# A change to a kernel

A Trainium2 kernel in raw Bass. Each change is traced through the code before it is run; then its result is given, and at the end why.

## The inputs

From the reference program:

~~~python
kernel_name = 'mk_cond_seq_d2_seqx_r2_0f648b'
~~~

The reference program's inputs, by name, type and shape:

~~~text
x: float32 [8, 512, 512]
fside_BxS_0: float32 [8, 512]
cond_1024: float32 [8, 512]
L0_cond_Wq: float32 [512, 512]
L0_cond_bq: float32 [512]
L0_cond_Wk: float32 [512, 512]
L0_cond_bk: float32 [512]
L0_cond_Wv: float32 [512, 512]
L0_cond_bv: float32 [512]
L0_cond_W1: float32 [512, 2048]
L0_cond_b1: float32 [2048]
L0_cond_W2: float32 [2048, 512]
L0_cond_b2: float32 [512]
L0_cond_Wc: float32 [1024, 3072]
L0_cond_bc: float32 [3072]
L0_cond_ln1_g: float32 [512]
L0_cond_ln1_b: float32 [512]
L0_cond_ln2_g: float32 [512]
L0_cond_ln2_b: float32 [512]
L1_cond_norm1_g: float32 [512]
L1_cond_norm1_b: float32 [512]
L1_cond_Wq: float32 [512, 512]
L1_cond_Wk: float32 [512, 512]
L1_cond_Wv: float32 [512, 512]
L1_cond_Wo: float32 [512, 512]
L1_cond_norm2_g: float32 [512]
L1_cond_norm2_b: float32 [512]
L1_cond_W1: float32 [512, 2048]
L1_cond_W2: float32 [2048, 512]
L1_cond_ada_W: float32 [512, 3072]
L1_cond_ada_b: float32 [3072]
~~~

## The kernel

This version passes the check below. Parts that the changes do not touch are left out, as marked.

~~~python
from contextlib import ExitStack
import concourse.bass as bass
import numpy as np
from concourse import mybir
F32 = mybir.dt.float32
F32R = mybir.dt.float32r
ACT = mybir.ActivationFunctionType
ALU = mybir.AluOpType
AX = mybir.AxisListType
B, S, D = 8, 512, 512
P = 128
KC = D // P
TT = S // P
FF = 4 * D
FC = FF // P
H = 16
HD = D // H
HG = P // HD
EPS = 1e-5
SCALE0 = float(D) ** -0.5
SCALE1 = float(HD) ** -0.5
PA, PB, PC, PD = range(4)
TURN_TRANSPOSES = [KC, KC, KC + 3 * H, KC]
W_UNITS = [6, FC, 8, FC]
W_FIRST = [0, 6, 6 + FC, 14 + FC]
def seq(phase, n):
# ... lines 27 to 32 stand in the diff
T_ORDER = [(0, 0), (0, 1), (0, 2), (1, 0), (1, 1)]
for _h in range(H):
    T_ORDER += [x for x in ((_h + 2, 0), (_h + 2, 1), (_h + 1, 2)) if x[0] < H]
T_USE = {x: i for i, x in enumerate(T_ORDER)}
def build(nc, a):
    ctx = ExitStack()
    with ctx:
        def sb(name, shape, dt=F32):
            return ctx.enter_context(nc.sbuf_tensor(name, shape, dt))
        def sem(name):
            return ctx.enter_context(nc.semaphore(name))
        R = sb("pe_operands", [P, 40960], F32R)
# ... lines 45 to 48 left out
        XH, XL = r(32768, KC, S), r(34816, KC, S)
        A_W = [[r(W_SLOT * (2 * w + part), KC, D) for part in range(2)] for w in range(3)]
        A_QH, A_QL, A_KH, A_KL, A_VH, A_VL, A_PH, A_PL = [r(12288 + 2048 * i, 4, 512) for i in range(8)]
# ... lines 52 to 55 left out
        HH = [r(36864 + 1024 * i, 512) for i in range(4)]
        HL = [r(36864 + 1024 * i + 512, 512) for i in range(4)]
        C_W = [[r(W_SLOT * (2 * w + part), KC, D) for part in range(2)] for w in range(4)]
        VS = r(16384, TT, H * 96)
        VSH = VS.rearrange("p t (h c) -> p t h c", c=96)
# ... lines 61 to 64 left out
        PTH = [r(at, TT, S) for at in (27136, 36864)]
        PTL = [r(at, TT, S) for at in (29184, 38912)]
        OTH, OTL = XH, XL
        MM = sb("minus_max_split", [P, 3, TT, 2], F32R)
        ID_R = sb("identity_r", [P, P], F32R)
        F = sb("work", [P, 12288])
        def f(at, *shape):
            ap = F[:, at:at + int(np.prod(shape))]
            return ap if len(shape) == 1 else ap.rearrange("p (a b) -> p a b", b=shape[-1])
        XLN, Y, XRES = f(0, TT, D), f(2048, KC, S), f(4096, TT, D)
        TMP = [f(6144, 512), f(6656, 512)]
        GATE = f(7168, 512)
        A_P = f(7680, TT, S)
        A_VT = [f(9728, 512), f(10240, 512)]
        BV = f(10752, 512)
# ... lines 80 to 90 stand in the diff
        COND_ROWS = F[0:B, 0:1024]
        VEC_ROWS = F[0:104, 1024:1152]
        ID_F = sb("identity", [P, P])
        MINUS_HALF = sb("minus_half", [P, TT])
        COS, SIN = sb("cos", [P, TT, HD]), sb("sin", [P, TT, HD])
        CT = sb("cond_T", [P, 8, B])
        ST_ = sb("silu_T", [P, 4, B])
        SE = sb("silu_exp", [P, 4, B])
        VEC = sb("vectors_T", [P, 104])
        MOD = sb("mod_T", [P, 4, 4, B])
        LN_SCALE = sb("ln_scale", [P, 4, KC, B])
        LN_SHIFT = sb("ln_shift", [P, 4, KC, B])
        STATS = sb("bn_stats", [P, TT, 6])
# ... lines 104 to 114 stand in the diff
            return ap[bass.ds(n, 1)].rearrange("o (t p) d -> p (o t) d", p=P)
        const_ld, vec_done, const_evac, consts = sem("const_loaded"), sem("const_transposed"), sem("const_evacuated"), sem("pool_consts")
        idr_rdy, silu_a = sem("identity_r_ready"), sem("silu_steps")
        modw_ld, modw_done = [sem("mod_weights_0"), sem("mod_weights_1")], sem("mod_products")
        mod_steps, gates_st = sem("mod_steps"), sem("gates_stored")
        gate_evac = sem("gate_evacuated")
        w_ld, w_split = [sem("weights_0"), sem("weights_1")], sem("weights_split")
        xln_ld, ln_v, ln_rstd = sem("ln_input_loaded"), sem("ln_steps"), sem("rstd_ready")
        t_done, t_evac = sem("transposed"), sem("transpose_evacuated")
        y_rdy, xh_rdy, xl_rdy = sem("y_ready"), sem("xh_ready"), sem("xl_ready")
        res_ld, gate_ld, tmp_rdy, res_step, res_done, stored = (
            sem("residual_loaded"), sem("gate_loaded"), sem("branch_ready"), sem("gated"), sem("residual_added"), sem("stored"))
        row_ld = sem("bias_rows_loaded")
        a_qkv, a_qkh, a_evac, a_vhi, a_vlo = sem("a_qkv_done"), sem("a_qk_hi"), sem("a_qkv_evacuated"), sem("a_v_hi"), sem("a_v_lo")
        a_s, a_mx, a_exp, a_pp, a_ppa, a_ppe, a_rs = (sem("a_scores"), sem("a_max"), sem("a_exp"), sem("a_probs_T"),
                                                     sem("a_probs_T_hi"), sem("a_probs_T_lo"), sem("a_row_sum_inv"))
        a_pv = sem("a_attn")
        m_up = {ph: sem(f"up_done_{ph}") for ph in (PB, PD)}
        m_gelu = {ph: sem(f"gelu_{ph}") for ph in (PB, PD)}
        m_hi = {ph: sem(f"hidden_hi_{ph}") for ph in (PB, PD)}
        m_lo = {ph: sem(f"hidden_lo_{ph}") for ph in (PB, PD)}
        m_down = {ph: sem(f"down_done_{ph}") for ph in (PB, PD)}
        b_gelu = sem("b_out_gelu")
# ... lines 138 to 154 stand in the diff
            if not last:
                return phase, n + 1
            return (phase + 1, 0) if phase < PD else None
        def over_sequences(eng, body, phase):
            body(phase, 0, True, False)
            with eng.Fori(1, B - 1) as n:
                body(phase, n, False, False)
            body(phase, B - 1, False, True)
        block = ctx.enter_context(nc.Block())
        @block.sync
        def _(sp):
            sp.dma_start(COND_ROWS[:, 0:512], a["fside"]).then_inc(const_ld, 16)
            sp.dma_start(COND_ROWS[:, 512:1024], a["cond"]).then_inc(const_ld, 16)
            at = 0
            for name in ("bc", "ada_b", "ln1_g", "ln1_b", "ln2_g", "ln2_b", "n1_g", "n1_b", "n2_g", "n2_b", "bq", "bk", "b1"):
                rows = a[name].shape[0] // P
# ... lines 171 to 174 left out
            for g in range(4):
                src = a[("bc", "ada_b")[g // 2]][(0, 3, 2, 5)[g] * D:((0, 3, 2, 5)[g] + 1) * D]
                sp.dma_start(GBIAS[:, g * D:(g + 1) * D], src.partition_broadcast(B)).then_inc(const_ld, 16)
            def load_unit(u):
# ... lines 179 to 182 left out
                if phase in (PA, PC):
                    w = a[(("Wq0", "Wk0", "Wv0"), ("Wq1", "Wk1", "Wv1", "Wo1"))[phase == PC][j // 2]]
                    src = w.rearrange("(k p) n -> p k n", p=P)[:, 2 * (j % 2):2 * (j % 2) + 2, :]
# ... lines 186 to 204 left out
            def load_ln(phase, n):
                if phase > PA:
                    since(sp, stored, 16 * (seq(phase - 1, n) + 1))
                first = isinstance(n, int) and n == 0
# ... lines 209 to 214 left out
                else:
                    sp.wait_ge(t_done, transposes_before(phase, n) - TURN_TRANSPOSES[phase])
                sp.dma_start(XLN, tokens(x_in[phase], n)).then_inc(xln_ld, 16)
            def load_residual(phase, n):
                turn = seq(phase, n)
                since(sp, stored, 16 * turn)
                sp.dma_start(XRES, tokens(x_in[phase], n)).then_inc(res_ld, 16)
                sp.dma_start(GATE, gates_d[phase, bass.ds(n, 1), :].rearrange("o d -> (o d)").partition_broadcast(P)).then_inc(gate_ld, 16)
            sp.wait_ge(modw_done, 12)
            for u in range(2, 6):
                load_unit(u)
            sp.dma_start(XLN, tokens(x_in[PA], 0)).then_inc(xln_ld, 16)
# ... lines 227 to 239 stand in the diff
                if last and phase < PD:
                    for j in range(8 if phase == PB else 2):
                        load_unit(W_FIRST[phase + 1] + j)
                sp.wait_ge(res_done, TT * (seq(phase, n) + 1))
                sp.dma_start(tokens(x_out[phase], n), XRES).then_inc(stored, 16)
                if nxt:
                    load_residual(*nxt)
                if last and phase == PA:
                    sp.dma_start(B2, a["b2"].partition_broadcast(P)).then_inc(row_ld, 16)
            for phase in range(4):
                over_sequences(sp, body, phase)
            sp.wait_ge(stored, 16 * 4 * B)
        @block.gpsimd
        def _(pool):
# ... lines 254 to 261 left out
            def add_residual(phase, n):
                turn = seq(phase, n)
                pool.wait_ge(res_ld, 16 * (turn + 1))
                for t in range(TT):
# ... lines 266 to 270 left out
                    else:
                        pool.wait_ge(tmp_rdy, TT * (turn) + t + 1)
                    pool.tensor_tensor(XRES[:, t], XRES[:, t], TMP[t % 2], ALU.add).then_inc(res_done, 1)
            rstd(0)
            def plain_body(phase, n, first, last):
                nxt = after(phase, n, last)
                if nxt:
                    rstd(seq(*nxt))
                add_residual(phase, n)
            def c_body(phase, n, first, last):
                for u in range(2 * TT):
# ... lines 282 to 308 stand in the diff
        @block.vector
        def _(dve):
            dve.wait_ge(consts, 3)
            dve.tensor_copy(ID_R[:], ID_F[:]).then_inc(idr_rdy, 1)
            dve.wait_ge(vec_done, 1)
            dve.tensor_copy(CT[:], PS[:, 0, 0:64].rearrange("p (k b) -> p k b", b=B)).then_inc(const_evac, 1)
# ... lines 315 to 317 left out
            dve.tensor_scalar(SE[:], SE[:], 1.0, None, ALU.add).then_inc(silu_a, 1)
            dve.wait_ge(silu_a, 2)
            dve.reciprocal(SE[:], SE[:]).then_inc(silu_a, 1)
# ... lines 321 to 345 left out
            for layer in range(2):
                dve.wait_ge(modw_done, 6 * layer + 6)
                for half in range(2):
# ... lines 349 to 351 left out
                    src = PS[:, 1 + layer, 64 * half:64 * half + 64].rearrange("p (v b) -> p v b", b=B)
# ... lines 353 to 445 left out
            def mlp_body(phase, n, first, last):
# ... lines 447 to 471 left out
                for t in range(TT):
                    tmp_free(turn, t)
                    if phase == PB:
                        dve.tensor_tensor(TMP[t % 2], PS[:, t, :], B2, ALU.add).then_inc(tmp_rdy, 1)
                    else:
                        dve.tensor_tensor(TMP[t % 2], PS[:, t, :], GATE, ALU.mult).then_inc(tmp_rdy, 1)
            def c_body(phase, n, first, last):
                turn = seq(phase, n)
                nxt = after(phase, n, last)
                if first:
                    dve.wait_ge(const_ld, 16 * N_CONST)
                    dve.wait_ge(m_down[PB], FC * B)
# ... lines 484 to 495 stand in the diff
                    if u == 0:
                        since(dve, c_oadd, H * n)
                    dve.tensor_tensor(dst, src, COS[:, t].unsqueeze(1).broadcast_to([P, H, HD]), ALU.mult).then_inc(c_rot, 1)
                    dve.tensor_tensor(rot[:, :, 0:HD // 2], src[:, :, 1::2],
                                      SIN[:, t, 0:HD // 2].unsqueeze(1).broadcast_to([P, H, HD // 2]), ALU.mult).then_inc(c_rot, 1)
                    dve.wait_ge(c_rot, 16 * n + 2 * u + 2)
                    dve.tensor_tensor(rot[:, :, HD // 2:HD], src[:, :, 0::2],
                                      SIN[:, t, HD // 2:HD].unsqueeze(1).broadcast_to([P, H, HD // 2]), ALU.mult).then_inc(c_evac, 1)
                def stack(h):
                    i = h % 2
                    dve.wait_ge(t_done, transposes_c(n, h - 2, 1))
                    cols = slice(h * HD, (h + 1) * HD)
                    for x, (src, st, hi2, lo) in enumerate(((QF, QS[i], slice(0, 2), slice(64, 96)), (KF, KS[i], slice(0, 3, 2), slice(32, 64)))):
                        out = st.rearrange("p t (c d) -> p t c d", d=HD)[:, :, hi2, :]
# ... lines 510 to 521 stand in the diff
                    dve.tensor_scalar(MM[:, h % 3, :, 0], MX1[:, h % 3], -1.0, None, ALU.mult).then_inc(c_mm, 1)
                    dve.wait_ge(c_mm, 2 * (H * n + h) + 1)
                    dve.scalar_tensor_tensor(MM[:, h % 3, :, 1], MX1[:, h % 3], -1.0, MM[:, h % 3, :, 0].bitcast(F32),
# ... lines 525 to 572 stand in the diff
                for t in range(TT):
                    dve.wait_ge(c_wo, TT * n + t + 1)
                    tmp_free(turn, t)
                    dve.tensor_tensor(TMP[t % 2], PS[:, t, :], GATE, ALU.mult).then_inc(tmp_rdy, 1)
# ... lines 577 to 579 left out
        def _(act):
            act.wait_ge(const_evac, 1)
            act.activation(SE[:], CT[:, 4:8], ACT.Exp, scale=-1.0).then_inc(silu_a, 1)
            def evacuate_y(phase, n):
                turn = seq(phase, n)
                since(act, xl_rdy, KC * turn)
                for k in range(KC):
                    act.wait_ge(t_done, transposes_before(phase, n) - KC + k + 1)
                    act.activation(Y[:, k], PS[:, 6 + k % 2, :], ACT.Identity,
# ... lines 589 to 597 stand in the diff
            evacuate_y(PA, 0)
            split_x(PA, 0, None)
            def a_body(phase, n, first, last):
                nxt = after(phase, n, last)
                since(act, a_s, TT * n)
                for u in range(2 * KC):
                    hi, vec = ((A_QH, VECQ), (A_KH, VECK))[u // KC]
                    k = u % KC
                    act.wait_ge(a_qkv, 12 * n + u + 1)
                    act.activation(hi[:, k], PS[:, u % 4, :], ACT.Identity, bias=VEC[:, vec + k:vec + k + 1]).then_inc(a_qkh, 1)
                since(act, a_pv, TT * n)
# ... lines 609 to 614 left out
                for s in range(TT):
                    act.wait_ge(a_mx, 8 * n + 2 * s + 2)
                    act.activation(A_P[:, s], PS[:, s, :], ACT.Exp, bias=NB[:, s:s + 1], scale=SCALE0,
                                   accum_out=SM[:, s:s + 1]).then_inc(a_exp, 1)
                for s in range(TT):
                    act.wait_ge(a_pp, TT * n + s + 1)
                    act.activation(A_PH[:, s], PS[:, 4 + s % 2, :], ACT.Identity).then_inc(a_ppa, 1)
                if nxt:
                    split_x(*nxt, (phase, n))
            def mlp_body(phase, n, first, last):
                nxt = after(phase, n, last)
                for j in range(FC):
                    act.wait_ge(m_up[phase], FC * n + j + 1)
# ... lines 628 to 634 stand in the diff
                    since(act, m_down[phase], FC * n + j - 3)
                    act.activation(HH[j % 4], HID[j % 4], ACT.Identity).then_inc(m_hi[phase], 1)
                    if j == 10 and nxt:
                        evacuate_y(*nxt)
                if nxt:
                    split_x(*nxt, (phase, n))
                if phase == PB:
                    for t in range(TT):
                        act.wait_ge(tmp_rdy, TT * seq(phase, n) + t + 1)
                        act.activation(TMP[t % 2], TMP[t % 2], ACT.Gelu).then_inc(b_gelu, 1)
            def c_body(phase, n, first, last):
                nxt = after(phase, n, last)
# ... lines 647 to 655 stand in the diff
                def evacuate_q(h):
                    since(act, c_st, 64 * n + TT * max(h - 2, 0))
                    evacuate(h, 0, 96, QT[h % 3][0:96])
                def evacuate_k(h):
                    evacuate(h, 1, 96, KT[h % 3][0:96])
# ... lines 661 to 710 stand in the diff
        @block.tensor
        def _(pe):
            def product(out, x, w, start, stop):
                (xh, xl), (wh, wl) = x, w
                pe.matmul(out, xh, wh, start=start, stop=False)
                pe.matmul(out, xh, wl, start=False, stop=False)
                return pe.matmul(out, xl, wh, start=False, stop=stop)
            pe.wait_ge(const_ld, 16 * N_CONST)
            pe.wait_ge(consts, 3)
            for k in range(8):
                pe.transpose(PS[:, 0, B * k:B * k + B], COND_ROWS[:, P * k:P * k + P], ID_F[0:B, 0:B])
# ... lines 722 to 724 left out
            for blk in range(12):
# ... lines 726 to 732 left out
                if is_gate:
                    g = 2 * layer + (v > 2)
                    for k in range(kn):
                        mm = pe.matmul(PS[0:B, 3 + g, :], c[:, k, :], w[:, k, :], start=k == 0, stop=k == kn - 1)
                else:
                    at = [x for x in range(6) if x not in ((0, 3), (2, 5))[layer]].index(v)
                    for fc in range(KC):
                        o = PS[:, 1 + layer, 32 * at + B * fc:32 * at + B * fc + B]
                        for k in range(kn):
                            mm = pe.matmul(o, w[:, k, P * fc:P * fc + P], c[:, k, :], start=k == 0, stop=k == kn - 1)
                mm.then_inc(modw_done, 1)
            def transpose_x(phase, n):
                turn = seq(phase, n)
                pe.wait_ge(ln_v, LN_STEPS * (turn + 1))
                for k in range(KC):
                    since(pe, y_rdy, KC * turn + k - 1)
                    for t in range(TT):
                        mm = pe.transpose(PS[:, 6 + k % 2, P * t:P * t + P], XLN[:, t, P * k:P * k + P], ID_F[:])
# ... lines 751 to 753 left out
            def a_body(phase, n, first, last):
# ... lines 755 to 758 left out
                for u in range(2 * KC):
# ... lines 760 to 764 left out
                    wh, wl = A_W[u // KC]
                    for k in range(KC):
                        if u == 0:
                            pe.wait_ge(xl_rdy, KC * turn + k + 1)
                        cols = slice(P * fc, P * fc + P)
                        mm = product(PS[:, u % 4, :], (wh[:, k, cols], wl[:, k, cols]), (XH[:, k], XL[:, k]), k == 0, k == KC - 1)
                    mm.then_inc(a_qkv, 1)
                for t in range(TT):
                    pe.wait_ge(a_evac, 12 * n + 8 + t - 3)
                    wh, wl = A_W[2]
                    for k in range(KC):
                        cols = slice(P * t, P * t + P)
                        mm = product(PS[:, t, :], (XH[:, k, cols], XL[:, k, cols]), (wh[:, k], wl[:, k]), k == 0, k == KC - 1)
                    mm.then_inc(a_qkv, 1)
                for s in range(TT):
                    pe.wait_ge(a_evac, 12 * n + 8 + s + 1)
                    for k in range(KC):
                        cols = slice(P * s, P * s + P)
                        mm = product(PS[:, s, :], (A_QH[:, k, cols], A_QL[:, k, cols]), (A_KH[:, k], A_KL[:, k]), k == 0, k == KC - 1)
# ... lines 784 to 786 left out
                def transpose_p(s):
                    pe.wait_ge(a_exp, TT * n + s + 1)
                    since(pe, a_ppe, TT * n + s - 1)
                    for t in range(TT):
                        mm = pe.transpose(PS[:, 4 + s % 2, P * t:P * t + P], A_P[:, s, P * t:P * t + P], ID_F[:])
                    mm.then_inc(a_pp, 1)
                def attend(s):
                    pe.wait_ge(a_ppe, TT * n + s + 1)
                    if s == 0:
                        pe.wait_ge(a_vlo, TT * n + TT)
                    for t in range(TT):
                        cols = slice(P * t, P * t + P)
                        mm = product(PS[:, s, :], (A_PH[:, s, cols], A_PL[:, s, cols]), (A_VH[:, t], A_VL[:, t]), t == 0, t == TT - 1)
                    mm.then_inc(a_pv, 1)
# ... lines 801 to 806 left out
            def mlp_body(phase, n, first, last):
                turn = seq(phase, n)
                nxt = after(phase, n, last)
                def up(j):
# ... lines 811 to 816 left out
                    for k in range(KC):
                        if j == 0:
                            pe.wait_ge(xl_rdy, KC * turn + k + 1)
                        mm = product(PS[:, 4 + j % 2, :], (wh[:, k], wl[:, k]), (XH[:, k], XL[:, k]), k == 0, k == KC - 1)
                    mm.then_inc(m_up[phase], 1)
                def down(j):
                    pe.wait_ge(m_lo[phase], FC * n + j + 1)
                    _, w = w_chunk(phase, j)
                    for t in range(TT):
                        if j == 0:
                            pe.wait_ge(tmp_rdy, TT * (turn - 1) + t + 1)
                        cols = slice(P * t, P * t + P)
                        mm = product(PS[:, t, :], (HH[j % 4][:, cols], HL[j % 4][:, cols]), w, j == 0, j == FC - 1)
                    mm.then_inc(m_down[phase], 1)
                up(0)
                for j in range(FC):
                    if j + 1 < FC:
# ... lines 834 to 836 left out
                        transpose_x(*nxt)
            def c_body(phase, n, first, last):
                turn = seq(phase, n)
# ... lines 840 to 857 stand in the diff
                    if use < 2:
                        since(pe, y_rdy, KC * (turn + 1))
                    else:
                        pe.wait_ge(t_evac, 48 * n + use - 1)
                    return PS[:, 6 + use % 2, :].bitcast(F32R)
                def transpose_qk(h, what):
# ... lines 864 to 866 left out
                    for t in range(TT):
                        mm = pe.transpose(bank[0:96, P * t:P * t + P], st[:, t], ID_R[:])
                    mm.then_inc(t_done, 1)
                def transpose_m(h):
                    bank = transpose_bank(h, 2)
                    pe.wait_ge(c_mm, 2 * (H * n + h) + 2)
                    for t in range(TT):
                        mm = pe.transpose(bank[0:2, P * t:P * t + P], MM[:, h % 3, t], ID_R[:])
                    mm.then_inc(t_done, 1)
                def scores(h, s):
                    e = TT * h + s
# ... lines 878 to 884 stand in the diff
                def scores_t(h, t):
# ... lines 886 to 891 stand in the diff
                    if t == 0:
                        since(pe, c_oadd, H * n + h)
                    pe.wait_ge(c_pl, 64 * n + TT * h + t + 1)
                    v = VS[:, t, 96 * h:96 * h + 96]
                    pe.matmul(PS[0:96, 5, :], v, PTH[h % 2][:, t], start=t == 0, stop=False)
# ... lines 897 to 952 stand in the diff
    "x": "x", "fside": "fside_BxS_0", "cond": "cond_1024",
    "Wq0": "L0_cond_Wq", "bq": "L0_cond_bq", "Wk0": "L0_cond_Wk", "bk": "L0_cond_bk", "Wv0": "L0_cond_Wv", "bv": "L0_cond_bv",
    "W1_0": "L0_cond_W1", "b1": "L0_cond_b1", "W2_0": "L0_cond_W2", "b2": "L0_cond_b2", "Wc": "L0_cond_Wc", "bc": "L0_cond_bc",
# ... lines 956 to 960 left out
def rope_tables():
    inv = (1.0 / 10000.0 ** (np.arange(0, HD, 2, dtype=np.float32) / np.float32(HD))).astype(np.float32)
    freqs = np.outer(np.arange(S, dtype=np.float32), inv).astype(np.float32)
# ... lines 964 to 977 left out
~~~

## The check

Each version is built for the chip and then run in the instruction-level simulator with its race detector on. The run must end, and the outputs must be finite and agree with the reference within bounds. A version can fail by a data race, a semaphore race, a deadlock, NaN or inf, wrong values, a read of memory that it has not written, or a refusal by the build. The simulator fills memory that was never written with NaN and refuses most reads of bytes that still belong to an earlier tile.

## Change 1, to the kernel above

~~~diff
--- before.py
+++ after.py
@@ -27,6 +27,8 @@
     return n + B * phase
 def transposes_before(phase, n):
     return KC + sum([KC * B, KC * B, (KC + 3 * H) * B][:phase]) + TURN_TRANSPOSES[phase] * n
+QKV_BANK = [4, 5, 2, 3]
+QKV_FREE = [1, 1, 3, 4]
 N_CONST = 21
 LN_STEPS = 14
 MOD_STEPS = 16
@@ -80,11 +82,11 @@
         HID = [f(7680 + 512 * i, 512) for i in range(4)]
         B2 = f(9728, 512)
         KF, QF = XLN, Y
-        PE = [f(7680 + 512 * i, 512) for i in range(3)]
-        DEN = [f(9216, 512), f(9728, 512)]
-        OA = [f(10240, 512), f(10752, 512)]
-        SL, RC = f(11264, 512), f(11776, 512)
-        ROT = [SL, RC]
+        PE = [f(7680 + 512 * i, 512) for i in range(TT)]
+        OA = [f(9728, 512), f(10240, 512)]
+        ROT = [f(10752, 512), f(11264, 512)]
+        SLD = [F[64 * (i % 2):64 * (i % 2) + 64, 10752 + 512 * (i // 2):11264 + 512 * (i // 2)] for i in range(4)]
+        RC = f(11776, 512)
         STAGE = sb("weight_stage", [P, 2, 1024])
         STAGE_W = [F[:, 4096 * i:4096 * (i + 1)] for i in range(2)]
         GROW, GBIAS = F[0:B, 8192:10240], F[0:B, 10240:12288]
@@ -104,11 +106,14 @@
         MV = sb("mean_var", [P, TT, 2])
         VEPS, RSTD = sb("var_eps", [P, TT]), sb("rstd", [P, TT])
         MX, NB, SM, RS = sb("row_max", [P, 4]), sb("minus_scaled_max", [P, 4]), sb("row_sum", [P, 4]), sb("row_sum_inv", [P, 4])
+        DEN = sb("denominators", [P, 2, HG, S // P])
+        DENI = sb("denominators_inv", [P, 2, HG, S // P])
         MX1 = sb("row_max_heads", [P, 3, TT])
         PS = ctx.enter_context(nc.psum_tensor("psum", [P, 8, 512], F32))
         VECQ, VECK, VECB1 = 80, 84, 88
         x_mid = [nc.dram_tensor(f"x_after_{c}", (B, S, D), F32, kind="Internal").ap() for c in "abc"]
         gates_d = nc.dram_tensor("gates", (4, B, D), F32, kind="Internal").ap()
+        den_d = nc.dram_tensor("denominators_inv_rows", (2, HG, S), F32, kind="Internal").ap()
         x_in = [a["x"], *x_mid]
         x_out = [*x_mid, a["out"]]
         def tokens(ap, n):
@@ -138,17 +143,19 @@
         c_ones, c_qkv, c_rot, c_evac, c_rope, c_vhi = sem("c_ones"), sem("c_qkv_done"), sem("c_rot_steps"), sem("c_qkv_evacuated"), sem("c_rope"), sem("c_v_hi")
         c_stack, c_s, c_max, c_mm, c_st, c_exp = sem("c_stacks"), sem("c_scores"), sem("c_max"), sem("c_minus_max"), sem("c_scores_T"), sem("c_exp")
         c_phd, c_pha, c_pl = sem("c_probs_hi_dve"), sem("c_probs_hi_act"), sem("c_probs_lo")
-        c_o, c_ocp, c_oadd, c_rc, c_on, c_oh, c_ol = (sem("c_attn"), sem("c_attn_copied"), sem("c_attn_summed"), sem("c_denominator_inv"),
-                                                     sem("c_attn_normalised"), sem("c_attn_hi"), sem("c_attn_lo"))
-        c_wo, c_woe = sem("c_out_done"), sem("c_out_evacuated")
+        c_o, c_ocp, c_oadd, c_on, c_oh, c_ol = (sem("c_attn"), sem("c_attn_copied"), sem("c_attn_summed"), sem("c_attn_normalised"), sem("c_attn_hi"), sem("c_attn_lo"))
+        c_wo, c_wok = sem("c_out_done"), sem("c_out_chunk_done")
+        c_den, c_deni, c_denst, c_rcld = (sem("c_denominators_compact"), sem("c_denominators_inverted"),
+                                          sem("c_denominators_inv_stored"), sem("c_denominators_inv_rows"))
         def since(eng, semaphore, value):
             if not isinstance(value, int) or value > 0:
                 eng.wait_ge(semaphore, value)
-        def operand_free(eng, phase, n):
-            if phase < 0:
-                return
-            s, per = [(a_qkv, 12), (m_up[PB], FC), (c_wo, TT), (m_up[PD], FC)][phase]
-            since(eng, s, per * n + per)
+        def operand_free(eng, phase, n, k):
+            if phase == PC and k < KC - 1:
+                since(eng, c_wok, (KC - 1) * n + k + 1)
+            else:
+                s, per = [(a_qkv, 12), (m_up[PB], FC), (c_wo, TT), (m_up[PD], FC)][phase]
+                since(eng, s, per * n + per)
         def transposes_c(n, h, what):
             return transposes_before(PC, n) + (T_USE[h, what] + 1 if h >= 0 else 0)
         def after(phase, n, last):
@@ -227,13 +234,32 @@
             sp.wait_ge(gates_st, 16)
             load_residual(PA, 0)
             sp.dma_start(BV, a["bv"].partition_broadcast(P)).then_inc(row_ld, 16)
+            def denominators(n, h, nxt):
+                g, q = h // HG, h % HG
+                sp.wait_ge(c_ocp, H * n + h + 1)
+                if q == 0:
+                    since(sp, c_deni, KC * n + g - 1)
+                sp.dma_start(DEN[:, g % 2, q, :], SLD[h % 4][32:33, :].rearrange("o (p i) -> (o p) i", i=S // P)).then_inc(c_den, 16)
+                if q == HG - 1:
+                    sp.wait_ge(c_deni, KC * n + g + 1)
+                    sp.dma_start(den_d[g % 2].rearrange("q (p i) -> p q i", i=S // P), DENI[:, g % 2]).then_inc(c_denst, 16)
+                    sp.wait_ge(c_denst, 16 * (KC * n + g + 1))
+                    since(sp, c_on, KC * n + g)
+                    for r_ in range(HG):
+                        sp.dma_start(RC[HD * r_:HD * r_ + HD], den_d[g % 2, r_].partition_broadcast(HD)).then_inc(c_rcld, 16)
             def body(phase, n, first, last):
                 if first and phase in (PB, PD):
                     for j in range(2, 6):
                         load_unit(W_FIRST[phase] + j)
                 nxt = after(phase, n, last)
+                if phase == PC:
+                    for h in range(11):
+                        denominators(n, h, nxt)
                 if nxt:
                     load_ln(*nxt)
+                if phase == PC:
+                    for h in range(11, H):
+                        denominators(n, h, nxt)
                 if first and phase in (PB, PD):
                     for j in range(6, FC):
                         load_unit(W_FIRST[phase] + j)
@@ -282,27 +308,21 @@
                     dst = (QF, KF)[u // TT][:, u % TT]
                     pool.wait_ge(c_evac, 12 * n + u + 1)
                     pool.tensor_tensor(dst, dst, ROT[u % 2], ALU.add).then_inc(c_rope, 1)
-                for h in range(H + 1):
-                    if h >= HG and (h % HG == 1 or h == H):
-                        g = (h - 1) // HG - 1 if h < H else KC - 1
-                        pool.wait_ge(c_rc, KC * n + g + 1)
-                        pool.tensor_tensor(OA[g % 2], OA[g % 2], RC, ALU.mult).then_inc(c_on, 1)
-                    if h < H:
-                        for t in range(TT):
-                            if t < 3:
-                                pool.wait_ge(c_phd, 48 * n + 3 * h + t + 1)
-                            else:
-                                pool.wait_ge(c_pha, H * n + h + 1)
-                            pool.tensor_tensor(PTL[h % 2][:, t], PE[(TT * h + t) % 3], PTH[h % 2][:, t].bitcast(F32),
-                                               ALU.subtract).then_inc(c_pl, 1)
+                def low(g):
+                    pool.wait_ge(c_oh, KC * n + g + 1)
+                    pool.tensor_tensor(OTL[:, g], OA[g % 2], OTH[:, g].bitcast(F32), ALU.subtract).then_inc(c_ol, 1)
+                for h in range(H):
+                    for t in range(TT):
+                        hi_done = c_pha if t % 2 == 0 else c_phd
+                        pool.wait_ge(hi_done, 32 * n + 2 * h + t // 2 + 1)
+                        pool.tensor_tensor(PTL[h % 2][:, t], PE[t], PTH[h % 2][:, t].bitcast(F32), ALU.subtract).then_inc(c_pl, 1)
+                    if h in (7, 11, 15):
+                        low(h // HG - 1)
                     if h == 14:
                         nxt = after(phase, n, last)
                         if nxt:
                             rstd(seq(*nxt))
-                    if h >= HG and (h % HG == 1 or h == H):
-                        g = (h - 1) // HG - 1 if h < H else KC - 1
-                        pool.wait_ge(c_oh, KC * n + g + 1)
-                        pool.tensor_tensor(OTL[:, g], OA[g % 2], OTH[:, g].bitcast(F32), ALU.subtract).then_inc(c_ol, 1)
+                low(KC - 1)
                 add_residual(phase, n)
             for phase in range(4):
                 over_sequences(pool, c_body if phase == PC else plain_body, phase)
@@ -484,12 +504,12 @@
                     for i in range(3):
                         dve.memset(KT[i][96:98].bitcast(F32), 1.0).then_inc(c_ones, 1)
                     for t in range(TT):
-                        dve.memset(VSH[:, t, :, 64:96].bitcast(F32), 1.0).then_inc(c_ones, 1)
+                        dve.memset(VSH[:, t, :, HD:64].bitcast(F32), 1.0).then_inc(c_ones, 1)
                 since(dve, c_on, KC * n)
                 for u in range(2 * TT):
                     t = u % TT
                     dst = (QF, KF)[u // TT][:, t].rearrange("p (h d) -> p h d", d=HD)
-                    src = PS[:, u % 4, :].rearrange("p (h d) -> p h d", d=HD)
+                    src = PS[:, QKV_BANK[t], :].rearrange("p (h d) -> p h d", d=HD)
                     rot = ROT[u % 2].rearrange("p (h d) -> p h d", d=HD)
                     dve.wait_ge(c_qkv, 12 * n + u + 1)
                     since(dve, c_rope, 8 * n + u - 1)
@@ -510,12 +530,12 @@
                         dve.tensor_copy(out, src[:, :, cols].unsqueeze(2).broadcast_to([P, TT, 2, HD])).then_inc(c_stack, 1)
                         dve.wait_ge(c_stack, 4 * (H * n + h) + 2 * x + 1)
                         dve.tensor_tensor(st[:, :, lo], src[:, :, cols], st[:, :, 0:HD].bitcast(F32), ALU.subtract).then_inc(c_stack, 1)
-                def maxima(h):
-                    since(dve, c_mm, 2 * (H * n + max(h - 2, 0)))
-                    for s in range(TT):
-                        e = TT * h + s
-                        dve.wait_ge(c_s, 64 * n + e + 1)
-                        dve.reduce_max(MX1[:, h % 3, s:s + 1], PS[:, e % 2, :], AX.X).then_inc(c_max, 1)
+                def maximum(h, s):
+                    if s == 0:
+                        since(dve, c_mm, 2 * (H * n + max(h - 2, 0)))
+                    e = TT * h + s
+                    dve.wait_ge(c_s, 64 * n + e + 1)
+                    dve.reduce_max(MX1[:, h % 3, s:s + 1], PS[:, e % 2, :], AX.X).then_inc(c_max, 1)
                 def minus_max(h):
                     dve.wait_ge(c_max, 64 * n + TT * h + TT)
                     dve.wait_ge(t_done, transposes_c(n, h - 3, 2))
@@ -525,48 +545,73 @@
                                              ALU.mult, ALU.subtract).then_inc(c_mm, 1)
                 def sum_head(h):
                     g, q = h // HG, h % HG
-                    rows = slice(HD * q, HD * (q + 1))
-                    dve.wait_ge(c_ocp, 2 * (H * n + h) + 2)
                     if q == 0:
                         since(dve, c_ol, KC * n + g - 1)
-                    dve.tensor_tensor(OA[g % 2][rows], PS[0:HD, 5, :], SL[rows], ALU.add).then_inc(c_oadd, 1)
-                    if q == HG - 1:
-                        since(dve, c_on, KC * n + g)
-                        dve.reciprocal(RC, DEN[g % 2]).then_inc(c_rc, 1)
+                    dve.wait_ge(c_ocp, H * n + h + 1)
+                    dve.tensor_tensor(OA[g % 2][HD * q:HD * (q + 1)], PS[64:96, 5, :], SLD[h % 4][0:HD], ALU.add).then_inc(c_oadd, 1)
+                def invert(g):
+                    dve.wait_ge(c_den, 64 * (KC * n + g + 1))
+                    since(dve, c_denst, 16 * (KC * n + g - 1))
+                    dve.reciprocal(DENI[:, g % 2], DEN[:, g % 2]).then_inc(c_deni, 1)
+                def normalise(g):
+                    dve.wait_ge(c_rcld, 64 * (KC * n + g + 1))
+                    dve.wait_ge(c_oadd, H * n + HG * (g + 1))
+                    dve.tensor_tensor(OA[g % 2], OA[g % 2], RC, ALU.mult).then_inc(c_on, 1)
+                def v_low(t):
+                    dve.wait_ge(c_vhi, TT * n + t + 1)
+                    dve.tensor_tensor(VSH[:, t, :, 0:HD], PS[:, QKV_BANK[t], :].rearrange("p (h d) -> p h d", d=HD),
+                                      VSH[:, t, :, 64:96].bitcast(F32), ALU.subtract).then_inc(c_evac, 1)
+                def prob_hi(h, t):
+                    dve.wait_ge(c_exp, 64 * n + TT * h + t + 1)
+                    if t == 1:
+                        since(dve, c_o, H * n + h - 1)
+                    dve.tensor_copy(PTH[h % 2][:, t], PE[t]).then_inc(c_phd, 1)
                 dve.wait_ge(c_rope, 8 * n + 8)
                 stack(0)
+                v_low(0)
                 stack(1)
-                for t in range(TT):
-                    dve.wait_ge(c_vhi, TT * n + t + 1)
-                    dve.tensor_tensor(VSH[:, t, :, HD:2 * HD], PS[:, t, :].rearrange("p (h d) -> p h d", d=HD),
-                                      VSH[:, t, :, 0:HD].bitcast(F32), ALU.subtract).then_inc(c_evac, 1)
-                maxima(0)
+                v_low(1)
+                maximum(0, 0)
+                maximum(0, 1)
+                v_low(2)
+                maximum(0, 2)
+                maximum(0, 3)
                 minus_max(0)
+                v_low(3)
                 stack(2)
-                maxima(1)
-                for h in range(H + 1):
-                    if h + 1 < H:
-                        minus_max(h + 1)
+                for s in range(TT):
+                    maximum(1, s)
+                minus_max(1)
+                for h in range(H + 2):
+                    if h >= 2:
+                        sum_head(h - 2)
+                    if h < H:
+                        prob_hi(h, 1)
+                    if h + 2 < H:
+                        maximum(h + 2, 0)
+                        maximum(h + 2, 1)
+                    if h in (6, 10, 14):
+                        invert((h - 6) // HG)
+                    if h in (7, 11, 15):
+                        normalise((h - 7) // HG)
+                    if h < H:
+                        prob_hi(h, 3)
+                    if h + 2 < H:
+                        maximum(h + 2, 2)
+                        maximum(h + 2, 3)
                     if h + 3 < H:
                         stack(h + 3)
-                    if h < H:
-                        for t in range(3):
-                            e = TT * h + t
-                            dve.wait_ge(c_exp, 64 * n + e + 1)
-                            if t == 0:
-                                since(dve, c_o, H * n + h - 1)
-                            dve.tensor_copy(PTH[h % 2][:, t], PE[e % 3]).then_inc(c_phd, 1)
                     if h + 2 < H:
-                        maxima(h + 2)
-                    if h >= 1:
-                        sum_head(h - 1)
+                        minus_max(h + 2)
                     if h == 14 and nxt:
                         ln_stats(seq(*nxt))
-                    if h == 15 and nxt:
+                    if h == 16 and nxt:
                         ln_norm(seq(*nxt))
+                invert(KC - 1)
                 if last:
                     for j in range(2):
                         split_chunk(PD, j)
+                normalise(KC - 1)
                 if nxt:
                     split_x(seq(*nxt))
                 dve.wait_ge(gate_ld, 16 * (turn + 1))
@@ -589,9 +634,9 @@
                                    scale=LN_SCALE[:, phase, k, bass.ds(n, 1)], bias=LN_SHIFT[:, phase, k, bass.ds(n, 1)]).then_inc(y_rdy, 1)
             def split_x(phase, n, prev):
                 turn = seq(phase, n)
-                if prev:
-                    operand_free(act, *prev)
                 for k in range(KC):
+                    if prev:
+                        operand_free(act, *prev, k)
                     act.wait_ge(y_rdy, KC * turn + k + 1)
                     act.activation(XH[:, k], Y[:, k], ACT.Identity).then_inc(xh_rdy, 1)
             act.wait_ge(mod_steps, MOD_STEPS)
@@ -628,7 +673,6 @@
                     since(act, m_lo[phase], FC * n + j - 3)
                     if first and phase == PD and j == 0:
                         act.wait_ge(c_pl, 64 * B)
-                        act.wait_ge(c_rc, KC * B)
                     bias = VEC[:, VECB1 + j:VECB1 + j + 1] if phase == PB else 0.0
                     act.activation(HID[j % 4], PS[:, 4 + j % 2, :], ACT.Gelu, bias=bias).then_inc(m_gelu[phase], 1)
                     act.wait_ge(m_gelu[phase], FC * n + j + 1)
@@ -647,9 +691,9 @@
                 if first:
                     act.wait_ge(m_down[PB], FC * B)
                 since(act, c_o, H * n)
-                for t in range(TT):
+                def v_hi(t):
                     act.wait_ge(c_qkv, 12 * n + 8 + t + 1)
-                    act.activation(VSH[:, t, :, 0:HD], PS[:, t, :].rearrange("p (h d) -> p h d", d=HD), ACT.Identity).then_inc(c_vhi, 1)
+                    act.activation(VSH[:, t, :, 64:96], PS[:, QKV_BANK[t], :].rearrange("p (h d) -> p h d", d=HD), ACT.Identity).then_inc(c_vhi, 1)
                 def evacuate(h, what, rows, dst):
                     act.wait_ge(t_done, transposes_c(n, h, what))
                     act.activation(dst, PS[0:rows, 6 + T_USE[h, what] % 2, :], ACT.Identity).then_inc(t_evac, 1)
@@ -661,50 +705,59 @@
                 def evacuate_m(h):
                     evacuate(h, 2, 2, QT[h % 3][96:98])
                 def copy_out(h):
-                    g, q = h // HG, h % HG
-                    rows = slice(HD * q, HD * (q + 1))
                     act.wait_ge(c_o, H * n + h + 1)
-                    if q == 0:
-                        since(act, c_rc, KC * n + g - 1)
-                    act.activation(DEN[g % 2][rows], PS[64:96, 5, :], ACT.Identity).then_inc(c_ocp, 1)
                     since(act, c_oadd, H * n + h - 3)
+                    since(act, c_den, 16 * (H * n + h - 3))
                     if h == 0:
                         act.wait_ge(c_rope, 8 * n + 8)
-                    act.activation(SL[rows], PS[HD:2 * HD, 5, :], ACT.Identity).then_inc(c_ocp, 1)
+                    act.activation(SLD[h % 4], PS[0:64, 5, :], ACT.Identity).then_inc(c_ocp, 1)
                 def normalised_hi(g):
                     act.wait_ge(c_on, KC * n + g + 1)
                     act.activation(OTH[:, g], OA[g % 2], ACT.Identity).then_inc(c_oh, 1)
+                def exponential(h, t):
+                    e = TT * h + t
+                    act.wait_ge(c_st, 64 * n + e + 1)
+                    since(act, c_pl, 64 * n + e - 3)
+                    if h == 0 and t == 0 and first:
+                        act.wait_ge(m_lo[PB], FC * B)
+                    act.activation(PE[t], PS[:, 2 + e % 3, :], ACT.Exp, scale=SCALE1).then_inc(c_exp, 1)
+                def prob_hi(h, t):
+                    act.wait_ge(c_exp, 64 * n + TT * h + t + 1)
+                    if t == 0:
+                        since(act, c_o, H * n + h - 1)
+                    act.activation(PTH[h % 2][:, t], PE[t], ACT.Identity).then_inc(c_pha, 1)
+                v_hi(0)
+                v_hi(1)
                 evacuate_q(0)
                 evacuate_k(0)
+                v_hi(2)
+                v_hi(3)
                 evacuate_m(0)
                 evacuate_q(1)
                 evacuate_k(1)
-                for h in range(H + 1):
+                for h in range(H + 2):
                     if h < H:
-                        for t in range(TT):
-                            if t == 0 and h + 2 < H:
-                                evacuate_q(h + 2)
-                            if t == 1 and h + 2 < H:
-                                evacuate_k(h + 2)
-                            if t == 2 and h + 1 < H:
-                                evacuate_m(h + 1)
-                            e = TT * h + t
-                            act.wait_ge(c_st, 64 * n + e + 1)
-                            since(act, c_pl, 64 * n + max(e - 2, 0))
-                            if h == 0 and t == 0 and first:
-                                act.wait_ge(m_lo[PB], FC * B)
-                            act.activation(PE[e % 3], PS[:, 2 + e % 3, :], ACT.Exp, scale=SCALE1).then_inc(c_exp, 1)
-                    if h >= 1:
-                        copy_out(h - 1)
+                        exponential(h, 0)
+                    if h >= 2:
+                        copy_out(h - 2)
                     if h < H:
-                        act.wait_ge(c_exp, 64 * n + TT * h + TT)
-                        since(act, c_o, H * n + h - 1)
-                        act.activation(PTH[h % 2][:, 3], PE[(TT * h + 3) % 3], ACT.Identity).then_inc(c_pha, 1)
-                    if h >= HG and h % HG == 1:
-                        normalised_hi(h // HG - 1)
+                        exponential(h, 1)
+                        prob_hi(h, 0)
+                    if h + 2 < H:
+                        evacuate_q(h + 2)
+                        evacuate_k(h + 2)
+                    if h < H:
+                        exponential(h, 2)
+                        exponential(h, 3)
+                        prob_hi(h, 2)
+                    if h + 1 < H:
+                        evacuate_m(h + 1)
+                    if h in (7, 11, 15):
+                        normalised_hi((h - 7) // HG)
+                if nxt:
+                    evacuate_y(*nxt)
                 normalised_hi(KC - 1)
                 if nxt:
-                    evacuate_y(*nxt)
                     split_x(*nxt, (phase, n))
             for phase in range(4):
                 over_sequences(act, (a_body, mlp_body, c_body, mlp_body)[phase], phase)
@@ -840,18 +893,20 @@
                 nxt = after(phase, n, last)
                 if first:
                     pe.wait_ge(w_split, 2 * W_FIRST[PD])
-                for u in range(3 * TT):
+                def project(u):
                     t = u % TT
                     if u >= 4:
                         pe.wait_ge(c_evac, 12 * n + u - 3)
                     else:
-                        pe.wait_ge(tmp_rdy, TT * (turn - 1) + t + 1)
+                        pe.wait_ge(tmp_rdy, TT * (turn - 1) + QKV_FREE[u])
+                        if first and u < 2:
+                            pe.wait_ge(m_gelu[PB], FC * B)
                     wh, wl = C_W[u // TT]
                     for k in range(KC):
                         if u == 0:
                             pe.wait_ge(xl_rdy, KC * turn + k + 1)
                         cols = slice(P * t, P * t + P)
-                        mm = product(PS[:, t, :], (XH[:, k, cols], XL[:, k, cols]), (wh[:, k], wl[:, k]), k == 0, k == KC - 1)
+                        mm = product(PS[:, QKV_BANK[t], :], (XH[:, k, cols], XL[:, k, cols]), (wh[:, k], wl[:, k]), k == 0, k == KC - 1)
                     mm.then_inc(c_qkv, 1)
                 def transpose_bank(h, what):
                     use = T_USE[h, what]
@@ -878,7 +933,7 @@
                     if s == 0:
                         pe.wait_ge(t_evac, 48 * n + T_USE[h, 1] + 1)
                     if e < 2:
-                        pe.wait_ge(c_evac, 12 * n + 12)
+                        pe.wait_ge(tmp_rdy, TT * turn)
                     else:
                         pe.wait_ge(c_max, 64 * n + e - 1)
                     pe.matmul(PS[:, e % 2, :], QT[h % 3][0:96, P * s:P * s + P], KT[h % 3][0:96], start=True, stop=True).then_inc(c_s, 1)
@@ -886,6 +941,8 @@
                     e = TT * h + t
                     if t == 0:
                         pe.wait_ge(t_evac, 48 * n + T_USE[h, 2] + 1)
+                    if e == 0:
+                        pe.wait_ge(c_evac, 12 * n + 12)
                     since(pe, c_exp, 64 * n + max(e - 2, 0))
                     pe.matmul(PS[:, 2 + e % 3, :], KT[h % 3][0:98, P * t:P * t + P], QT[h % 3][0:98], start=True, stop=True).then_inc(c_st, 1)
                 def attend(h, t):
@@ -897,56 +954,67 @@
                     mm = pe.matmul(PS[0:96, 5, :], v, PTL[h % 2][:, t], start=False, stop=t == TT - 1)
                     if t == TT - 1:
                         mm.then_inc(c_o, 1)
+                for u in range(10):
+                    project(u)
                 if first:
                     pe.wait_ge(c_ones, 7)
                 transpose_qk(0, 0)
                 transpose_qk(0, 1)
-                for s in range(TT):
-                    scores(0, s)
+                project(10)
+                scores(0, 0)
+                scores(0, 1)
+                project(11)
+                scores(0, 2)
+                scores(0, 3)
                 transpose_m(0)
                 transpose_qk(1, 0)
                 transpose_qk(1, 1)
                 for s in range(TT):
                     scores(1, s)
-                for h in range(H):
-                    if h + 2 < H:
+                for h in range(H + 1):
+                    ahead = h + 2 < H
+                    if h < H:
+                        scores_t(h, 0)
+                        scores_t(h, 1)
+                    if ahead:
                         transpose_qk(h + 2, 0)
-                    scores_t(h, 0)
-                    if h + 2 < H:
                         transpose_qk(h + 2, 1)
-                    scores_t(h, 1)
+                    if h < H:
+                        scores_t(h, 2)
+                    if h >= 1:
+                        attend(h - 1, 0)
+                    if ahead:
+                        scores(h + 2, 0)
+                        scores(h + 2, 1)
+                    if h >= 1:
+                        attend(h - 1, 1)
+                    if h < H:
+                        scores_t(h, 3)
+                    if ahead:
+                        scores(h + 2, 2)
                     if h + 1 < H:
                         transpose_m(h + 1)
-                    scores_t(h, 2)
-                    if h + 2 < H:
-                        scores(h + 2, 0)
-                    scores_t(h, 3)
-                    if h + 2 < H:
-                        scores(h + 2, 1)
-                    if h >= 1:
-                        attend(h - 1, 0)
-                        attend(h - 1, 1)
-                    if h + 2 < H:
-                        scores(h + 2, 2)
                     if h >= 1:
                         attend(h - 1, 2)
+                    if ahead:
+                        scores(h + 2, 3)
+                    if h >= 1:
                         attend(h - 1, 3)
-                    if h + 2 < H:
-                        scores(h + 2, 3)
-                for t in range(TT):
-                    attend(H - 1, t)
                 if nxt:
                     pe.wait_ge(t_evac, 48 * n + 48)
                     transpose_x(*nxt)
                 pe.wait_ge(c_exp, 64 * n + 64)
+                pe.wait_ge(c_max, 64 * n + 64)
                 wh, wl = C_W[3]
-                for t in range(TT):
-                    for k in range(KC):
-                        if t == 0:
-                            pe.wait_ge(c_ol, KC * n + k + 1)
+                for k in range(KC):
+                    pe.wait_ge(c_ol, KC * n + k + 1)
+                    for t in range(TT):
                         cols = slice(P * t, P * t + P)
                         mm = product(PS[:, t, :], (OTH[:, k, cols], OTL[:, k, cols]), (wh[:, k], wl[:, k]), k == 0, k == KC - 1)
-                    mm.then_inc(c_wo, 1)
+                        if k == KC - 1:
+                            mm.then_inc(c_wo, 1)
+                        elif t == TT - 1:
+                            mm.then_inc(c_wok, 1)
             for phase in range(4):
                 over_sequences(pe, (a_body, mlp_body, c_body, mlp_body)[phase], phase)
 _INS = {
~~~

### Trace

1. The hunks, in order.
 - `QKV_BANK = [4, 5, 2, 3]` and `QKV_FREE = [1, 1, 3, 4]` are new.
 - PE grows to four tiles. OA and ROT move, and `SLD` packs four 64-partition tiles into the columns of ROT.
 - DEN and DENI are small tensors, with `den_d` in DRAM. `c_wok`, `c_den`, `c_deni`, `c_denst`, `c_rcld` are new. `c_rc` goes.
 - `operand_free` takes k.
 - SP gains `denominators`.
 - Pool loses the normalising multiply.
 - The V layout becomes low, ones, high.
 - DVE and ACT split the high probabilities. Their head loops run to H + 2.
 - TensorE interleaves projections and scores, and the output product becomes k-outer.

2. Work columns: PE covers 7680..9728, OA 9728..10752, ROT 10752..11776, RC 11776..12288. The last ends exactly at the size of F. SLD 0 and 1 share ROT[0] at partitions 0 and 64; SLD 2 and 3 share ROT[1]. No overlap within the head loop.

3. Are banks 4, 5, 2, 3 free for `project(0..3)`? In the first turn banks 4 and 5 were read by Gelu, and `pe.wait_ge(m_gelu[PB], FC * B)` covers them. Later turns follow `tmp_rdy` of the previous turn, behind all DVE sums and hence `c_ocp`; TensorE also waited for `c_exp` 64n+64. Banks 2 and 3 need TMP reads 3 and 4, which are the values in `QKV_FREE`. Units 4..11 wait for `c_evac` 12n+u-3, the evacuation of u-4. These close.

4. Scores use banks 0 and 1, no longer touched by QKV. `pe.wait_ge(tmp_rdy, TT * turn)` covers the previous TMP reads. The first transposed score waits for `c_evac` 12n+12, so banks 2, 3, 4 and 5 have been evacuated. For e=3 the wait is `c_exp` 1, the reader of bank 2 at e=0.

5. Does the start-up deadlock? TensorE issues units 0..9, transposes q0 and k0, unit 10, scores 0 and 1, unit 11, then scores 2 and 3. ACT does V high 0 and 1, q0, k0, V high 2 and 3, m0. DVE does stack 0, V low 0, stack 1, V low 1, two maxima, V low 2, two maxima. Unit 10 precedes V high 2, and score 2 needs only maximum 0. Unit 11 precedes V high 3, so m0 is reachable. No cycle is found here.

6. Probability counts: each engine adds 2 per head, so 32 per turn. Pool waits 32n + 2h + t//2 + 1 on ACT for t 0, 2 and DVE for t 1, 3. PE[t] is rewritten after `c_pl` 64n+e-3; at e=4 that is 1, the subtraction of e=0. PTH[h%2] is rewritten after `c_o` Hn+h-1, which covers head h-2; t=2 and t=3 follow t=0 and t=1 on their engines.

7. Middle trip h=6: ACT `exponential(6, 0)`, then `copy_out(4)`. That needs `c_o` 5, finished in TensorE trip 5. DVE `sum_head(4)` follows `c_ocp` 5, which lets TensorE start `attend(5, 0)`. Last trips: h=17 sums head 15, then `invert(3)`, then `normalise(3)`. ACT evacuates Y before the last `normalised_hi`; `ln_norm` at h=16 and `transpose_x` do not depend on it. Lines 209 to 214 of `load_ln` are left out, so its exact wait is not judged.

8. Output layout: rows 0..31 are V low, 32..63 ones, 64..95 V high. `copy_out` takes rows 0:64 and `sum_head` adds `PS[64:96]` to SLD rows 0:HD. One input is PSUM, so the two-SBUF-input quadrant rule is not met. SLD row 32 is the denominator. DMA and reload use the same (p i) order, so values agree.

9. The SLD source `SLD[h % 4][32:33, :].rearrange("o (p i) -> (o p) i", ...)` merges a one-partition axis with free elements. Is that legal for an SBUF-side DMA? The Trainium skill's DMA page says partitions come from dim 0, which makes this form doubtful, but the Trainium skill does not say how a merged size-one partition axis is lowered. It stays a secondary risk.

10. Group handling on SP: each head's DMA adds 16 to `c_den`. `invert(g)` waits 64*(4n+g+1), all four DMAs of the group, and the next group's first DMA cannot issue before `c_deni`. That total is sound. RC is reloaded after `c_on` 4n+g, and `den_d` slot g%2 is rewritten after `invert(g)`, behind `normalise(g-2)`, which waited for those reloads.

11. Reuse of SLD in `copy_out`: `since(act, c_den, 16 * (H * n + h - 3))`. At n=0, h=4 the value is 16, meant to prove that DMA 0 has finished reading SLD[0]. SP issues DMA 1 after `c_ocp` 2, DMA 2 after 3, DMA 3 after 4, with no wait on `c_den` between them. DMAs 0, 1, 2 and 3 can all be in flight. Can DMA 1's increments supply some of the 16? Yes: each is made of up to 16 engine completions, and the skill's DMA page states that completion is not FIFO per issuing engine and that two in-flight DMAs sharing one semaphore can satisfy an intermediate wait early.

12. Does another wait close it? `copy_out(4)` also waits `c_o` and `c_oadd` 1. `sum_head(0)` waits only `c_ocp`, not the DMA. `invert(0)` sits in DVE trip 6 after `sum_head(4)`, which itself needs `copy_out(4)`, so it cannot precede. For h=5 the value is 32, equally partial. At h=7 the value is 64, the whole group, and is safe. Printed older waits use group totals or one transfer at a time, for instance `stored`; this wait is new in kind.

13. The output product: banks 0 to 3 are free after `c_max` 64n+64 and `c_exp` 64n+64, and each bank holds one group with k inside. `c_wok` adds 3 per turn, at t=3, matching (KC-1)*n+k+1; k=3 uses `c_wo` 4n+4. XH[k] is then reusable.

14. Weighing: bank moves, probability counts and loop order close. The open fault is `c_den`: intermediate values 16 and 32 can be met by different DMAs' increments, with the overwrite of SLD[0] as the consequence. It occurs first at head 4 of the first C turn. A semaphore race report is the likeliest failure; the merged SBUF source pattern is a lesser possibility of refusal, and a detector that treats one queue as ordered would let it through.

Verdict before the run: it fails with a semaphore race (chance of passing: 30 in 100).

### Result

The version was refused by the build.

~~~text
AssertionError: Cannot rearrange SBTensorHandle or PSumTensorHandle across different partitions
  line 276, in _: over_sequences(sp, body, phase)
  line 166, in over_sequences: body(phase, 0, True, False)
  line 257, in body: denominators(n, h, nxt)
  line 242, in denominators: sp.dma_start(DEN[:, g % 2, q, :], SLD[h % 4][32:33, :].rearrange("o (p i) -> (o p) i", i=S // P)).then_inc(c_den, 16)
~~~

## Trying a fix

Step 9 named it: the assertion refuses `"o (p i) -> (o p) i"` on `SLD[h % 4][32:33, :]`, which makes one partition's 512 elements 128 partitions. Here the regrouping moves to DRAM. Step 11's partial `c_den` counts also need row copies ordered one after another.

~~~diff
--- before.py
+++ after.py
@@ -115,4 +115,5 @@
         gates_d = nc.dram_tensor("gates", (4, B, D), F32, kind="Internal").ap()
         den_d = nc.dram_tensor("denominators_inv_rows", (2, HG, S), F32, kind="Internal").ap()
+        den_rows_d = nc.dram_tensor("denominators_rows", (2, HG, S), F32, kind="Internal").ap()
         x_in = [a["x"], *x_mid]
         x_out = [*x_mid, a["out"]]
@@ -146,4 +147,5 @@
         c_o, c_ocp, c_oadd, c_on, c_oh, c_ol = (sem("c_attn"), sem("c_attn_copied"), sem("c_attn_summed"), sem("c_attn_normalised"), sem("c_attn_hi"), sem("c_attn_lo"))
         c_wo, c_wok = sem("c_out_done"), sem("c_out_chunk_done")
+        c_denld = sem("c_denominators_loaded")
         c_den, c_deni, c_denst, c_rcld = (sem("c_denominators_compact"), sem("c_denominators_inverted"),
                                           sem("c_denominators_inv_stored"), sem("c_denominators_inv_rows"))
@@ -240,6 +242,8 @@
                 if q == 0:
                     since(sp, c_deni, KC * n + g - 1)
-                sp.dma_start(DEN[:, g % 2, q, :], SLD[h % 4][32:33, :].rearrange("o (p i) -> (o p) i", i=S // P)).then_inc(c_den, 16)
+                sp.dma_start(den_rows_d[g % 2, q:q + 1, :], SLD[h % 4][32:33, :]).then_inc(c_den, 16)
+                sp.wait_ge(c_den, 16 * (H * n + h + 1))
                 if q == HG - 1:
+                    sp.dma_start(DEN[:, g % 2], den_rows_d[g % 2].rearrange("q (p i) -> p q i", i=S // P)).then_inc(c_denld, 16)
                     sp.wait_ge(c_deni, KC * n + g + 1)
                     sp.dma_start(den_d[g % 2].rearrange("q (p i) -> p q i", i=S // P), DENI[:, g % 2]).then_inc(c_denst, 16)
@@ -551,5 +555,5 @@
                     dve.tensor_tensor(OA[g % 2][HD * q:HD * (q + 1)], PS[64:96, 5, :], SLD[h % 4][0:HD], ALU.add).then_inc(c_oadd, 1)
                 def invert(g):
-                    dve.wait_ge(c_den, 64 * (KC * n + g + 1))
+                    dve.wait_ge(c_denld, 16 * (KC * n + g + 1))
                     since(dve, c_denst, 16 * (KC * n + g - 1))
                     dve.reciprocal(DENI[:, g % 2], DEN[:, g % 2]).then_inc(c_deni, 1)
~~~

The SBUF source stays one partition by 512, and the group load mirrors the existing `den_d` store. Waiting after each row orders its increment before the next, so 16 and 32 become exact. `c_deni` guards both DRAM slots and DEN. SP now blocks longer, but no wait depends on a later SP transfer in the printed order. The left-out wait of `load_ln` and faults hidden behind the refusal remain the main risks. Chance of passing: 72 in 100.

The patched version passed the check.

The pass confirms that the build accepts the row store and the regrouped DRAM load, and that the printed schedule ends with right values; the patched version was not run on a chip. The patch removes the refused view: the one-partition row goes to DRAM as it stands, and the split over partitions is made there. The wait after each row gives up the overlap of row transfers; one semaphore per SLD slot could keep it. The need for that wait, with all rows on `c_den`, rests on the rule for waits, and on the group load, which must not read `den_rows_d` before the row stores have landed.

## Why change 1 failed

The new leading axis would have 128 entries, each stepping four elements inside one partition's row, and that is no partition step. The message gives the deciding rule. The Trainium skill's SBUF page gives its ground for compute operands: partitions come from dim 0 alone, stepping one tensor row. Before the change ACT copied `PS[64:96, 5, :]` into DEN and DVE wrote its reciprocal to RC on the same partitions, so no SBUF row had to be spread over partitions.

On a chip. The build refuses this version, so no program exists and nothing reaches a chip.

The trace in hindsight. Step 9 reached the exact expression and called the form doubtful, then left it as "a secondary risk". It never wrote out the new axis against one row. The printed code shows the contrast: `tokens` merges axes on DRAM, while SBUF views such as `st.rearrange("p t (c d) -> p t c d", d=HD)` keep p alone in front. Step 14 then ranked a race above a refusal that precedes any schedule.

The race of steps 11 and 12 was never run, since the build stopped first. Its reasoning holds by the rule for waits: an uncounted increment is safe when ordered after the wait or after the counted increments, and DMA 1's was ordered after neither. In the patched version, SP waits for `16 * (H * n + h + 1)` on `c_den` before it issues the next row, so each later increment follows the counted ones.

To carry over. When a change spreads one SBUF row over partitions through a `rearrange`, write out the new leading axis as step and count: if it merges free elements into the partition axis, expect a build refusal, and rank that ahead of any race.
